# Recurrence phase: the tensor engine's waits for the score operands are moved into other matmul groups, and the third-last step is folded into the loop

A Trainium2 kernel in raw Bass, reviewed for correctness before it was run.

## The reference

~~~python
import numpy as np
import jax
import jax.numpy as jnp
def _softmax(x, axis=-1):
    return jax.nn.softmax(x, axis=axis)
def _gelu(x):
    return jax.nn.gelu(x, approximate=True)
def _silu(x):
    return jax.nn.silu(x)
def _sigmoid(x):
    return jax.nn.sigmoid(x)
def _layernorm(x, axis=-1, eps=1e-05):
    m = jnp.mean(x, axis=axis, keepdims=True)
    v = jnp.var(x, axis=axis, keepdims=True)
    return (x - m) / jnp.sqrt(v + eps)
def _scatter_add(tgt, idx, src, axis=0):
    return tgt.at[idx].add(src)
def _segment_sum(src, seg, n):
    return jax.ops.segment_sum(src, seg, n)
kernel_name = 'mk_macaron_d1_jaxref_r2_b5610b'
def setup_inputs(seed: int=0):
    np.random.seed(seed)
    _w = jnp.asarray
    def _L0_attn_setup():
        import jax, jax.numpy as jnp
        import numpy as np
        N_HIDDEN = 512
        N_HEADS = 16
        HEAD_DIM = N_HIDDEN // N_HEADS
        KERNEL = 4
        GN_EPS = 1e-05
        def _short_conv_1d(x, weight):
            F, K = weight.shape
            xp = jnp.pad(x, ((0, 0), (K - 1, 0), (0, 0)))
            shifts = jnp.stack([xp[:, i:i + x.shape[1], :] for i in range(K)], axis=-1)
            return jnp.sum(shifts * weight[None, None, :, :], axis=-1)
        key = jax.random.key(seed)
        ks = jax.random.split(key, 16)
        B, S = (4, 2048)
        H, Hd = (N_HEADS, N_HIDDEN)
        sc = 0.02
        inp = {'x': jax.random.normal(ks[0], (B, S, Hd), dtype=jnp.float32), 'Wq': jax.random.normal(ks[1], (Hd, Hd), dtype=jnp.float32) * sc, 'bq': jnp.zeros((Hd,), jnp.float32), 'Wk': jax.random.normal(ks[2], (Hd, Hd), dtype=jnp.float32) * sc, 'bk': jnp.zeros((Hd,), jnp.float32), 'Wv': jax.random.normal(ks[3], (Hd, Hd), dtype=jnp.float32) * sc, 'bv': jnp.zeros((Hd,), jnp.float32), 'q_conv': jax.random.normal(ks[4], (Hd, KERNEL), dtype=jnp.float32) * sc, 'k_conv': jax.random.normal(ks[5], (Hd, KERNEL), dtype=jnp.float32) * sc, 'v_conv': jax.random.normal(ks[6], (Hd, KERNEL), dtype=jnp.float32) * sc, 'Wa': jax.random.normal(ks[7], (Hd, H), dtype=jnp.float32) * sc, 'ba': jnp.zeros((H,), jnp.float32), 'Wb': jax.random.normal(ks[8], (Hd, H), dtype=jnp.float32) * sc, 'bb': jnp.zeros((H,), jnp.float32), 'Wg': jax.random.normal(ks[9], (Hd, Hd), dtype=jnp.float32) * sc, 'bg': jnp.zeros((Hd,), jnp.float32), 'gn_scale': jnp.ones((Hd,), jnp.float32), 'gn_bias': jnp.zeros((Hd,), jnp.float32), 'Wo': jax.random.normal(ks[10], (Hd, Hd), dtype=jnp.float32) * sc, 'bo': jnp.zeros((Hd,), jnp.float32)}
        return inp
    _L0_attn_in = _L0_attn_setup()
    def _L0_ffn_setup():
        import jax, jax.numpy as jnp
        import numpy as np
        DIM = 512
        def _reference_tuple_inner(x, W_r, W_k, W_v, mu_r, mu_k):
            B, T, C = x.shape
            x_prev = jnp.concatenate([jnp.zeros((B, 1, C), x.dtype), x[:, :-1, :]], axis=1)
            xr = mu_r * x + (1.0 - mu_r) * x_prev
            xk = mu_k * x + (1.0 - mu_k) * x_prev
            r = jax.nn.sigmoid(jnp.einsum('btc,dc->btd', xr, W_r))
            k = jnp.einsum('btc,dc->btd', xk, W_k)
            k_act = jnp.square(jax.nn.relu(k))
            out = r * jnp.einsum('btc,dc->btd', k_act, W_v)
            new_state = x[:, -1, :]
            return (out, new_state)
        key = jax.random.key(seed)
        ks = jax.random.split(key, 6)
        B, T, C = (8, 1024, DIM)
        x = jax.random.normal(ks[0], (B, T, C), dtype=jnp.float32)
        s = 1.0 / np.sqrt(C)
        W_r = jax.random.uniform(ks[1], (C, C), jnp.float32, -s, s)
        W_k = jax.random.uniform(ks[2], (C, C), jnp.float32, -s, s)
        W_v = jax.random.uniform(ks[3], (C, C), jnp.float32, -s, s)
        mu_r = jax.random.uniform(ks[4], (C,), jnp.float32)
        mu_k = jax.random.uniform(ks[5], (C,), jnp.float32)
        return {'x': x, 'W_r': W_r, 'W_k': W_k, 'W_v': W_v, 'mu_r': mu_r, 'mu_k': mu_k}
    _L0_ffn_in = _L0_ffn_setup()
    _d = {'L0_attn_x': _L0_attn_in['x'], 'L0_attn_Wq': _L0_attn_in['Wq'], 'L0_attn_bq': _L0_attn_in['bq'], 'L0_attn_Wk': _L0_attn_in['Wk'], 'L0_attn_bk': _L0_attn_in['bk'], 'L0_attn_Wv': _L0_attn_in['Wv'], 'L0_attn_bv': _L0_attn_in['bv'], 'L0_attn_q_conv': _L0_attn_in['q_conv'], 'L0_attn_k_conv': _L0_attn_in['k_conv'], 'L0_attn_v_conv': _L0_attn_in['v_conv'], 'L0_attn_Wa': _L0_attn_in['Wa'], 'L0_attn_ba': _L0_attn_in['ba'], 'L0_attn_Wb': _L0_attn_in['Wb'], 'L0_attn_bb': _L0_attn_in['bb'], 'L0_attn_Wg': _L0_attn_in['Wg'], 'L0_attn_bg': _L0_attn_in['bg'], 'L0_attn_gn_scale': _L0_attn_in['gn_scale'], 'L0_attn_gn_bias': _L0_attn_in['gn_bias'], 'L0_attn_Wo': _L0_attn_in['Wo'], 'L0_attn_bo': _L0_attn_in['bo'], 'L0_ffn_W_r': _L0_ffn_in['W_r'], 'L0_ffn_W_k': _L0_ffn_in['W_k'], 'L0_ffn_W_v': _L0_ffn_in['W_v'], 'L0_ffn_mu_r': _L0_ffn_in['mu_r'], 'L0_ffn_mu_k': _L0_ffn_in['mu_k']}
    _x0 = _d['L0_attn_x']
    _d['L0_attn_x'] = jax.random.normal(jax.random.fold_in(jax.random.key(seed), 1), (8, 1024, 512), dtype=_x0.dtype)
    del _x0
    return _d
def reference(L0_attn_x, L0_attn_Wq, L0_attn_bq, L0_attn_Wk, L0_attn_bk, L0_attn_Wv, L0_attn_bv, L0_attn_q_conv, L0_attn_k_conv, L0_attn_v_conv, L0_attn_Wa, L0_attn_ba, L0_attn_Wb, L0_attn_bb, L0_attn_Wg, L0_attn_bg, L0_attn_gn_scale, L0_attn_gn_bias, L0_attn_Wo, L0_attn_bo, L0_ffn_W_r, L0_ffn_W_k, L0_ffn_W_v, L0_ffn_mu_r, L0_ffn_mu_k):
    def _L0_attn_ref(x, Wq, bq, Wk, bk, Wv, bv, q_conv, k_conv, v_conv, Wa, ba, Wb, bb, Wg, bg, gn_scale, gn_bias, Wo, bo):
        import jax, jax.numpy as jnp
        import numpy as np
        N_HIDDEN = 512
        N_HEADS = 16
        HEAD_DIM = N_HIDDEN // N_HEADS
        KERNEL = 4
        GN_EPS = 1e-05
        def _short_conv_1d(x, weight):
            F, K = weight.shape
            xp = jnp.pad(x, ((0, 0), (K - 1, 0), (0, 0)))
            shifts = jnp.stack([xp[:, i:i + x.shape[1], :] for i in range(K)], axis=-1)
            return jnp.sum(shifts * weight[None, None, :, :], axis=-1)
        B, S, _ = x.shape
        h, d = (N_HEADS, HEAD_DIM)
        q = jax.nn.silu(_short_conv_1d(x @ Wq + bq, q_conv)).reshape(B, S, h, d)
        q = q / (jnp.linalg.norm(q, axis=-1, keepdims=True) + 1e-06)
        k = jax.nn.silu(_short_conv_1d(x @ Wk + bk, k_conv)).reshape(B, S, h, d)
        k = k / (jnp.linalg.norm(k, axis=-1, keepdims=True) + 1e-06)
        v = jax.nn.silu(_short_conv_1d(x @ Wv + bv, v_conv)).reshape(B, S, h, d)
        alpha = jax.nn.sigmoid(x @ Wa + ba)
        beta = jax.nn.sigmoid(x @ Wb + bb)
        out_gate = jax.nn.silu(x @ Wg + bg)
        qT = jnp.transpose(q, (1, 0, 2, 3))
        kT = jnp.transpose(k, (1, 0, 2, 3))
        vT = jnp.transpose(v, (1, 0, 2, 3))
        aT = jnp.transpose(alpha, (1, 0, 2))
        bT = jnp.transpose(beta, (1, 0, 2))
        def _step(Sst, inputs):
            q_t, k_t, v_t, a_t, b_t = inputs
            a = a_t[:, :, None, None]
            b = b_t[:, :, None, None]
            Sk = jnp.einsum('bhde,bhe->bhd', Sst, k_t)
            delta_gated = v_t - a_t[:, :, None] * Sk
            update = b * jnp.einsum('bhd,bhe->bhde', delta_gated, k_t)
            Sst = a * Sst + update
            o_t = jnp.einsum('bhde,bhe->bhd', Sst, q_t)
            return (Sst, o_t)
        S0 = jnp.zeros((B, h, d, d), dtype=x.dtype)
        _, outs = jax.lax.scan(_step, S0, (qT, kT, vT, aT, bT))
        outs = jnp.transpose(outs, (1, 0, 2, 3)).reshape(B, S, N_HIDDEN)
        g = outs.reshape(B, S, h, d)
        mu = jnp.mean(g, axis=(1, 3), keepdims=True)
        var = jnp.mean(jnp.square(g), axis=(1, 3), keepdims=True) - jnp.square(mu)
        g = (g - mu) * jax.lax.rsqrt(var + GN_EPS)
        y = g.reshape(B, S, N_HIDDEN) * gn_scale + gn_bias
        return out_gate * y @ Wo + bo
    def _L0_ffn_ref(x, W_r, W_k, W_v, mu_r, mu_k):
        import jax, jax.numpy as jnp
        import numpy as np
        DIM = 512
        def _reference_tuple_inner(x, W_r, W_k, W_v, mu_r, mu_k):
            B, T, C = x.shape
            x_prev = jnp.concatenate([jnp.zeros((B, 1, C), x.dtype), x[:, :-1, :]], axis=1)
            xr = mu_r * x + (1.0 - mu_r) * x_prev
            xk = mu_k * x + (1.0 - mu_k) * x_prev
            r = jax.nn.sigmoid(jnp.einsum('btc,dc->btd', xr, W_r))
            k = jnp.einsum('btc,dc->btd', xk, W_k)
            k_act = jnp.square(jax.nn.relu(k))
            out = r * jnp.einsum('btc,dc->btd', k_act, W_v)
            new_state = x[:, -1, :]
            return (out, new_state)
        return _reference_tuple_inner(x, W_r, W_k, W_v, mu_r, mu_k)[0]
    x = L0_attn_x
    x = x + 0.5 * _L0_ffn_ref(_layernorm(x, axis=-1), L0_ffn_W_r, L0_ffn_W_k, L0_ffn_W_v, L0_ffn_mu_r, L0_ffn_mu_k)
    x = x + _L0_attn_ref(_layernorm(x, axis=-1), L0_attn_Wq, L0_attn_bq, L0_attn_Wk, L0_attn_bk, L0_attn_Wv, L0_attn_bv, L0_attn_q_conv, L0_attn_k_conv, L0_attn_v_conv, L0_attn_Wa, L0_attn_ba, L0_attn_Wb, L0_attn_bb, L0_attn_Wg, L0_attn_bg, L0_attn_gn_scale, L0_attn_gn_bias, L0_attn_Wo, L0_attn_bo)
    x = x + 0.5 * _L0_ffn_ref(_layernorm(x, axis=-1), L0_ffn_W_r, L0_ffn_W_k, L0_ffn_W_v, L0_ffn_mu_r, L0_ffn_mu_k)
    return x
_drawn_inputs = setup_inputs
def setup_inputs(seed=0):
    import zlib
    import numpy as np
    out = dict(_drawn_inputs(seed))
    spreads = {'L0_attn_bq': (0.0, 0.8),
     'L0_attn_bk': (0.0, 0.8),
     'L0_attn_bv': (0.0, 0.8),
     'L0_attn_ba': (0.0, 2.0),
     'L0_attn_bb': (0.0, 0.8),
     'L0_attn_bg': (0.0, 0.8),
     'L0_attn_gn_scale': (1.0, 0.6),
     'L0_attn_gn_bias': (0.0, 0.742),
     'L0_attn_bo': (0.0, 0.1)}
    factors = {'L0_attn_Wa': 8.0, 'L0_attn_Wb': 8.0, 'L0_ffn_W_r': 3.182, 'L0_ffn_mu_r': 6.516}
    for name, (base, spread) in spreads.items():
        noise = np.random.default_rng([zlib.crc32(name.encode()), seed]).standard_normal(out[name].shape)
        drawn = base * np.exp(spread * noise) if base else spread * noise
        out[name] = jnp.asarray(drawn.astype(out[name].dtype))
    for name, factor in factors.items():
        out[name] = (out[name] * factor).astype(out[name].dtype)
    return out
~~~

## The kernel before

This version passed the check below.

Parts that the change does not touch are left out, as marked.

~~~python
from contextlib import ExitStack
import concourse.bass as bass
from concourse import mybir
F32 = mybir.dt.float32
F32R = mybir.dt.float32r
ALU = mybir.AluOpType
ACT = mybir.ActivationFunctionType
P = 128
C = 512
KT = C // P
B, S = 8, 1024
TOK = 512
NT = B * S // TOK
TPB = S // TOK
H, HD = 16, 32
HG = P // HD
CH = 32
NCH = S // CH
CPT = TOK // CH
TAPS = 4
LN_EPS = 1e-5
NQ, NK_, NV = range(3)
K_DECAY, K_BETA, K_QNORM, K_KNORM, K_QDECAY, K_KDECAY = range(6)
# ... lines 24 to 42 left out
def ffn_phase(nc, tag, src, dst, w_dram, mu_dram):
    with ExitStack() as ctx:
        def sb(name, shape, dt=F32):
            return ctx.enter_context(nc.sbuf_tensor(f"{tag}_{name}", shape, dt))
        def sem(name):
            return nc.alloc_semaphore(f"{tag}_{name}")
        W = {n: (sb(f"w{n}h", [P, KT, C], F32R), sb(f"w{n}l", [P, KT, C], F32R)) for n in "rkv"}
# ... lines 50 to 72 left out
        ps_mean = ctx.enter_context(nc.psum_tensor(f"{tag}_mean", [P, TOK], F32))
        ps_rstd = ctx.enter_context(nc.psum_tensor(f"{tag}_rstd", [P, TOK], F32))
        ring = [ctx.enter_context(nc.psum_tensor(f"{tag}_ring{n}", [P, TOK], F32)) for n in range(6)]
# ... lines 76 to 127 left out
        def _(dve):
            PER = 2
# ... lines 130 to 286 left out
        def _(pool):
# ... lines 288 to 304 left out
            build_identity(nc, pool, ident[:], ident_step)
            with pool.Fori(0, NT - 1) as t:
                slot(t, True)
            slot(NT - 1, False)
        @block.scalar
        def _(act):
# ... lines 311 to 376 left out
            high(0, "k", 1)
            with act.Fori(0, NT - 1) as t:
                slot(t, True)
            slot(NT - 1, False)
        @block.tensor
        def _(pe):
# ... lines 383 to 395 left out
            def project(t, n, nth, m, done):
# ... lines 397 to 399 left out
                if nth == 0:
                    if m == 0:
                        pe.wait_ge(relued, KT * t)
                    if m == 2:
                        pe.wait_ge(v_used, KT * t)
                elif m == 2:
                    pe.wait_ge(gated, KT * t + 2)
                product(nc, ring[(4 * nth + m) % 6][:], *W[n], m, mix_h[n], mix_l[n]).then_inc(done, 1)
# ... lines 408 to 412 left out
            def first_var():
                for i in range(2):
                    pe.wait_ge(squares0, i + 1)
                    for j in range(KT):
                        last = nc.tensor.matmul(ps_rstd[:, j:j + 1], half2[:, i, j * P:(j + 1) * P], mean_w[:, 0:1],
                                                start=(i == 0 and j == 0), stop=True, skip_group_check=True)
                last.then_inc(var_done, 1)
            def first_r():
# ... lines 421 to 461 left out
            slot(0, True, first=True)
            with pe.Fori(1, NT - 1) as t:
                slot(t, True)
            slot(NT - 1, False)
def attn_in_phase(nc, tag, src, streams, coeffs, last_decay, gate_dram, w_dram, wab_dram, bias_dram, ab_bias_dram, conv_dram):
    with ExitStack() as ctx:
        def sb(name, shape, dt=F32):
            return ctx.enter_context(nc.sbuf_tensor(f"{tag}_{name}", shape, dt))
        def pb(name):
            return ctx.enter_context(nc.psum_tensor(f"{tag}_ps_{name}", [P, TOK], F32))
        def sem(name):
            return nc.alloc_semaphore(f"{tag}_{name}")
        HROWS = slice(2 * H, 4 * H)
        BROWS = slice(4 * H, 6 * H)
        W = {n: (sb(f"w{n}h", [P, KT, C], F32R), sb(f"w{n}l", [P, KT, C], F32R)) for n in "qkvg"}
# ... lines 477 to 530 left out
        D_STEPS, D_UNITS, P_STEPS, P_UNITS = TAPS + 1, 8, 2 * TAPS, 4
        COEFF_DMAS = 16 * 7
# ... lines 533 to 541 left out
        def _(sp):
# ... lines 543 to 586 left out
            load_x(1)
            with sp.Fori(0, PAIRS - 1) as pair:
                for s in range(4):
                    slot(pair, s, True)
# ... lines 591 to 597 left out
        def _(dve):
# ... lines 599 to 732 left out
            bias_taps()
            with dve.Fori(0, NT // 2 - 1) as r:
                slot(2 * r, 0, 2)
                slot(2 * r + 1, 1, 2)
# ... lines 737 to 739 left out
        def _(pool):
# ... lines 741 to 749 left out
            def convolve(t, u):
                at = P_STEPS * (P_UNITS * t + u // 3)
                pad, out = padded[2], conv[2]
                def turn():
                    pool.sem_inc(pool_turns, 1)
                pool.wait_ge(biased, 12 * t + u + 1)
                turn()
# ... lines 757 to 775 left out
            weight_low("g")
            with pool.Fori(0, NT - 1) as t:
                slot(t, True)
            slot(NT - 1, False)
        @block.scalar
        def _(act):
# ... lines 782 to 787 left out
            def high(t, s):
                act.wait_ge(norm_step, t + 1)
                if not isinstance(t, int) or t > 1:
                    act.wait_ge(group_done, 16 * (t - 1))
                nc.scalar.activation(xh[s][:], xc[:], ACT.Copy).then_inc(x_high, 1)
# ... lines 793 to 804 left out
            def silu(t, u, more):
# ... lines 806 to 813 left out
                if j < 2:
                    act.wait_ge(silued, 12 * t + u + 1)
                    if u >= 4:
                        act.wait_ge(heads_summed, 8 * t + u - 3)
                    elif more:
                        act.wait_ge(halved2, t + 2)
                    else:
# ... lines 821 to 823 left out
            def slot(t, s, more):
# ... lines 825 to 827 left out
                for u in range(12):
# ... lines 829 to 831 left out
                    if u == 4:
# ... lines 833 to 836 left out
                        nc.scalar.activation(beta[HROWS, :], ps_ab[BROWS, :], ACT.Sigmoid,
                                             bias=ab_bias[BROWS, :]).then_inc(beta_ready, 1)
                    if more and u == 7:
                        deviation(t + 1)
                    if more and u == 10:
                        high(t + 1, 1 - s)
                act.wait_ge(heads_summed, 8 * t + 8)
# ... lines 844 to 855 left out
            act.wait_ge(ready, 1)
            act.sem_inc(gate_ready, KT)
            square(0)
            weight_high("v")
# ... lines 860 to 862 left out
            act.wait_ge(taps_ready, 1)
            with act.Fori(0, NT // 2 - 1) as r:
                slot(2 * r, 0, True)
                slot(2 * r + 1, 1, True)
# ... lines 867 to 869 left out
        def _(pe):
# ... lines 871 to 889 left out
            def slot(t, s, more):
# ... lines 891 to 894 left out
                for u in range(16):
                    j, m = divmod(u, KT)
                    if m == 0:
                        pe.wait_ge(w_split["qkvg"[j]], 1)
                    if more and u == 1:
                        mean(t + 1)
                    if u < 4:
# ... lines 902 to 907 left out
                    if 5 <= u < 13:
                        head_sums(t, u - 5)
                    if more and u == 7:
                        var(t + 1)
                    if more and u == 11:
                        spread_rstd(t + 1)
            pe.wait_ge(ready, 1)
            mean(0)
            var(0)
            spread_rstd(0)
            with pe.Fori(0, NT // 2 - 1) as r:
                slot(2 * r, 0, True)
                slot(2 * r + 1, 1, True)
            slot(NT - 2, 0, True)
            slot(NT - 1, 1, False)
DELTA, IN_BLOCK, OFF_BLOCK = range(3)
BLOCK = 4
PAIRS = B // 2
G = 2 * KT
def recurrence_masks():
    import numpy as np
    j, i = np.arange(P)[:, None] % CH, np.arange(CH)[None, :]
    kinds = [i == j, (i > j) & (i // BLOCK == j // BLOCK), (i > j) & (i // BLOCK != j // BLOCK)]
    return np.stack([np.tile(k, (1, G)) for k in kinds], axis=1).astype(np.float32)
def recurrence_phase(nc, tag, streams, coeffs, last_decay, masks_dram, o_all, parts):
    with ExitStack() as ctx:
        def sb(name, shape, dt=F32):
            return ctx.enter_context(nc.sbuf_tensor(f"{tag}_{name}", shape, dt))
        def pb(name, width):
            t = ctx.enter_context(nc.psum_tensor(f"{tag}_ps_{name}", [P, G * width * CH], F32))
            return t[:].rearrange("p (g w i) -> p g w i", g=G, i=CH)
        def sem(name):
            return nc.alloc_semaphore(f"{tag}_{name}")
# ... lines 941 to 968 left out
        early_loaded, late_loaded = [sem("early0"), sem("early1")], [sem("late0"), sem("late1")]
        qk_loaded, end_loaded = sem("qk"), sem("end_loaded")
        kb_ready, dmat_ready, dnorm_ready = sem("kb"), sem("dmat"), sem("dnorm")
        dpair_ready, kbt_ready, gqk_ready, kw_ready = sem("dpair"), sem("kbt"), sem("gqk"), sem("kw")
        scores_done, apair_ready, aint_ready, pt_ready, t2_ready = (
# ... lines 974 to 982 left out
        STEPS = NCH * PAIRS
        EARLY_LOADS, LATE_LOADS = 16 * (HG + 1), 16 * (HG + 1)
# ... lines 985 to 997 left out
                eng.dma_start(late[s][h * HD:(h + 1) * HD].rearrange("p k b g i -> p (k b) (g i)"),
                              coeff_rows(h, p, c, K_QDECAY, 2)).then_inc(late_loaded[s], 16)
            eng.dma_start(qkv[s][:].rearrange("p b s g i -> p b (s g i)"), chunk_rows(p, c)).then_inc(late_loaded[s], 16)
        def load_qk(eng, p, c):
            eng.dma_start(qk_pe[:].rearrange("p b s g i -> p b (s g i)"),
                          chunk_rows(p, c)[:, :, 0:2 * KT * CH]).then_inc(qk_loaded, 16)
        block = ctx.enter_context(nc.Block())
        @block.sync
        def _(sp):
            def load_early(p, c, s):
                for h in range(HG):
                    sp.dma_start(early[s][h * HD:(h + 1) * HD].rearrange("p k b g i -> p (k b) (g i)"),
                                 coeff_rows(h, p, c, K_DECAY, 4)).then_inc(early_loaded[s], 16)
                sp.dma_start(k_in[s][:].rearrange("p b g i -> p b (g i)"),
                             chunk_rows(p, c)[:, :, NK_ * KT * CH:(NK_ + 1) * KT * CH]).then_inc(early_loaded[s], 16)
            load_early(0, 0, 0)
            load_early(1, 0, 1)
            for m in (2, 3, 4):
                if m < 4:
                    sp.wait_ge(scores_done, m - 1)
                    load_qk(sp, m - 1, 0)
                sp.wait_ge(dnorm_ready, m - 1)
                load_early(m % PAIRS, m // PAIRS, m % 2)
            def slot(p, c):
                n = c * PAIRS + p
                more = (lambda ahead: not isinstance(n, int) or n + ahead < STEPS)
                if more(3):
                    sp.wait_ge(scores_done, n + 3)
                    sp.sem_inc(sp_turns, 1)
                    load_qk(sp, (p + 3) % PAIRS, c + (p + 3) // PAIRS)
                if more(2):
                    sp.wait_ge(zt_ready, n + 1)
                    sp.sem_inc(sp_turns, 1)
                    load_late(sp, (p + 2) % PAIRS, c + (p + 2) // PAIRS, p % 2)
                if more(5):
                    sp.wait_ge(dnorm_ready, n + 4)
                    sp.sem_inc(sp_turns, 1)
                    load_early((p + 5) % PAIRS, c + (p + 5) // PAIRS, (p + 1) % 2)
            with sp.Fori(0, NCH - 2) as c:
                for p in range(PAIRS):
                    slot(p, c)
            for c in (NCH - 2, NCH - 1):
                for p in range(PAIRS):
                    slot(p, c)
        @block.gpsimd
        def _(pool):
            mul = ALU.mult
            def scale(m, s, loads):
                pool.wait_ge(early_loaded[s], EARLY_LOADS * loads)
                if not isinstance(m, int) or m > 0:
                    pool.wait_ge(scores_done, m)
                    pool.wait_ge(kbt_ready, m)
                nc.gpsimd.tensor_tensor(kb[:], k_in[s][:].rearrange("p b g i -> p (b g) i"),
                                        early[s][:, K_BETA].rearrange("p b g i -> p (b g) i"), mul).then_inc(kb_ready, 1)
            def scale_more(m, s, s4):
                pool.wait_ge(dmat_ready, m + 1)
                if not isinstance(m, int) or m > 0:
                    pool.wait_ge(pt_ready, m)
                nc.gpsimd.tensor_tensor(d_norm[:], dmat[:].unsqueeze(1).to_broadcast(pair),
                                        early[s][:, K_QNORM:K_KNORM + 1].rearrange("p k b g i -> p k (b g) i"),
                                        mul).then_inc(dnorm_ready, 1)
                pool.wait_ge(dnorm_ready, m + 1)
                if not isinstance(m, int) or m > 0:
                    pool.wait_ge(apair_ready, m)
                nc.gpsimd.tensor_tensor(d_pair[:], d_norm[:, 1].unsqueeze(1).to_broadcast(pair),
                                        masks[:, IN_BLOCK:OFF_BLOCK + 1, :].rearrange("p w (g i) -> p w g i", i=CH),
                                        mul).then_inc(dpair_ready, 1)
                pool.wait_ge(kbt_ready, m + 1)
                if not isinstance(m, int) or m > 3:
                    pool.wait_ge(kwp_ready, m - 3)
                nc.gpsimd.tensor_tensor(kwp_next[s4][:, 0], kb_t[:], dmat[:, :, CH - 1:CH].to_broadcast(tile), mul).then_inc(kw_ready, 1)
            def first_inverse(m):
                pool.wait_ge(apair_ready, m + 1)
                if not isinstance(m, int) or m > 0:
                    pool.wait_ge(tf_ready, m)
                nc.gpsimd.tensor_tensor(tg[:, 0], masks[:, DELTA, :].rearrange("p (g i) -> p g i", i=CH), a_pair[:, 0],
                                        ALU.subtract).then_inc(t2_ready, 1)
            def decay_state(n, p, c):
                pool.wait_ge(state_ready, n)
                nc.gpsimd.tensor_tensor(s_decayed[:].rearrange("p (b g) i -> p b g i", b=2), state[:, 2 * p:2 * p + 2],
                                        end_decay[:, :, 2 * p:2 * p + 2, bass.ds(c, 1)].rearrange("p g b c -> p b g c")
                                        .to_broadcast([P, 2, KT, CH]), mul).then_inc(sdec_ready, 1)
            def decay_qk(m, s, loads):
                pool.wait_ge(late_loaded[s], LATE_LOADS * loads)
                if not isinstance(m, int) or m > 0:
                    pool.wait_ge(read_done, m)
                nc.gpsimd.tensor_tensor(gqk[:].rearrange("p w (b g) i -> p w b (g i)", b=2),
                                        qkv[s][:, :, NQ:NK_ + 1].rearrange("p b w g i -> p w b (g i)"),
                                        late[s][:].rearrange("p w b g i -> p w b (g i)"),
                                        mul).then_inc(gqk_ready, 1)
            scale(0, 0, 1)
            pool.wait_ge(masks_loaded, 16)
            scale_more(0, 0, 0)
            scale(1, 1, 1)
            first_inverse(0)
            scale_more(1, 1, 1)
            decay_qk(0, 0, 1)
            first_inverse(1)
            scale(2, 0, 2)
            scale_more(2, 0, 2)
            pool.wait_ge(state_zero, 1)
            pool.wait_ge(end_loaded, 16 * HG)
            def slot(p, c):
                n = c * PAIRS + p
                more = (lambda ahead: not isinstance(n, int) or n + ahead < STEPS)
                if more(3):
                    scale(n + 3, (p + 1) % 2, c * 2 + (p + 3) // 2 + 1)
                if more(2):
                    first_inverse(n + 2)
                decay_state(n, p, c)
                if more(1):
                    decay_qk(n + 1, (p + 1) % 2, c * 2 + (p + 1) // 2 + 1)
                if more(3):
                    scale_more(n + 3, (p + 1) % 2, (p + 3) % PAIRS)
            with pool.Fori(0, NCH - 1) as c:
                for p in range(PAIRS):
                    slot(p, c)
            for p in range(PAIRS):
                slot(p, NCH - 1)
        @block.vector
        def _(dve):
            tr = nc.vector.transpose
            def scans(m, s, loads):
                dve.wait_ge(early_loaded[s], EARLY_LOADS * loads)
                if not isinstance(m, int) or m > 0:
                    dve.wait_ge(kw_ready, m)
                    dve.wait_ge(dnorm_ready, m)
                nc.vector.tensor_tensor_scan(dmat[:].rearrange(flat), early[s][:, K_DECAY].rearrange("p b g i -> p (b g i)"),
                                             masks[:, DELTA, :], 0.0, ALU.mult, ALU.add).then_inc(dmat_ready, 1)
                dve.wait_ge(kb_ready, m + 1)
                tr(kb_t[:], kb[:]).then_inc(kbt_ready, 1)
            def triangles(m, s):
                dve.wait_ge(scores_done, m + 1)
                dve.wait_ge(dpair_ready, m + 1)
                if not isinstance(m, int) or m > 0:
                    dve.wait_ge(a_squared, m)
                    dve.wait_ge(g_ready, m)
                    dve.wait_ge(t2_ready, m)
# ... lines 1136 to 1156 left out
            def after_a(m):
                dve.wait_ge(a_squared, m + 1)
                if not isinstance(m, int) or m > 0:
                    dve.wait_ge(tg_done, m)
                    dve.wait_ge(tf_ready, m)
                tr(a2_t[:], ps_a[:, :, 0, :]).then_inc(a2t_ready, 1)
                nc.vector.tensor_tensor(tg[:, 1], a_pair[:, 1], ps_a[:, :, 1, :], ALU.subtract).then_inc(g_ready, 1)
            def after_f(m):
                dve.wait_ge(f_squared, m + 1)
                if not isinstance(m, int) or m > 0:
                    dve.wait_ge(f2_squared, m)
                    dve.wait_ge(y2_ready, m)
                nc.vector.tensor_tensor(yf[:, 0], tf[:, 0], ps_f[:, :, 0, :], ALU.subtract).then_inc(y1_ready, 1)
                tr(f2_t[:], ps_f[:, :, 1, :]).then_inc(f2t_ready, 1)
            def after_tg(m):
                dve.wait_ge(tg_done, m + 1)
                dve.wait_ge(t2_ready, m + 1)
                dve.wait_ge(g_ready, m + 1)
                if not isinstance(m, int) or m > 0:
                    dve.wait_ge(f_squared, m)
                    dve.wait_ge(y1_ready, m)
# ... lines 1178 to 1180 left out
            def after_f2(m):
                dve.wait_ge(f2_squared, m + 1)
                if not isinstance(m, int) or m > 0:
                    dve.wait_ge(f4_done, m)
                tr(f4_t[:], ps_f2[:, :, 1, :]).then_inc(f4t_ready, 1)
                dve.wait_ge(y1_ready, m + 1)
                if not isinstance(m, int) or m > 0:
                    dve.wait_ge(inv_ready, m)
                nc.vector.tensor_tensor(y2[:], yf[:, 0], ps_f2[:, :, 0, :], ALU.add).then_inc(y2_ready, 1)
            def turn_state(n, p):
                if not isinstance(n, int) or n > 1:
                    dve.wait_ge(state_ready, n - 1)
                    dve.wait_ge(read_done, n)
# ... lines 1194 to 1201 left out
            def first_stats(b, gs):
                dve.wait_ge(o_ready, STEPS - PAIRS + b // 2 + 1)
                for g in gs:
                    for half in range(TPB):
# ... lines 1206 to 1219 left out
            def slot(p, c):
                n = c * PAIRS + p
                more = (lambda ahead: not isinstance(n, int) or n + ahead < STEPS)
                if more(2):
                    triangles(n + 2, (p + 2) % PAIRS)
# ... lines 1225 to 1236 left out
                if more(1):
                    after_f2(n + 1)
                    turn_state(n + 1, (p + 1) % PAIRS)
                    new_state(n, p)
            with dve.Fori(0, NCH - 1) as c:
                for p in range(PAIRS):
                    slot(p, c)
# ... lines 1244 to 1246 left out
        def _(act):
            def f_square(m):
                act.wait_ge(f2t_ready, m + 1)
                if not isinstance(m, int) or m > 0:
                    act.wait_ge(f2_squared, m)
                nc.scalar.activation(yf[:, 1], ps_f[:, :, 1, :], ACT.Copy).then_inc(f2_ready, 1)
# ... lines 1253 to 1260 left out
            def write_terms(m, s):
                if not isinstance(m, int) or m > 0:
                    act.wait_ge(wrote, m)
                act.wait_ge(kw_ready, m + 1)
# ... lines 1265 to 1269 left out
            for h in range(HG):
                act.dma_start(end_decay[h * HD:(h + 1) * HD].rearrange("p g b c -> p (g b c)"),
                              last_decay[h].rearrange("g n -> (g n)").unsqueeze(0).to_broadcast([HD, B * NCH * KT])).then_inc(end_loaded, 16)
            load_late(act, 1, 0, 1)
            write_terms(0, 0)
            f_square(0)
            def slot(p, c):
                n = c * PAIRS + p
                more = not isinstance(n, int) or n + 1 < STEPS
                if more:
                    f_square(n + 1)
                update(n)
                output(n, p, c)
                if more:
                    write_terms(n + 1, (p + 1) % PAIRS)
            with act.Fori(0, NCH - 1) as c:
                for p in range(PAIRS):
                    slot(p, c)
            for p in range(PAIRS):
                slot(p, NCH - 1)
        @block.tensor
        def _(pe):
            def per_head(out, lhs_t, rhs, done, firsts=(0,)):
                pe.sem_inc(pe_turns, 1)
                for g in range(G):
                    for h in range(HG):
                        rows = slice(h * HD, (h + 1) * HD)
                        last = nc.tensor.matmul(out(rows, g), lhs_t(rows, g), rhs(rows, g), start=g in firsts,
                                                stop=True, skip_group_check=True)
                last.then_inc(done, 1)
            def scores_operands(m):
                pe.wait_ge(qk_loaded, 16 * (m + 1))
                pe.wait_ge(kb_ready, m + 1)
            def scores(m):
                per_head(lambda r, g: ps_scores[r, g, :, :], lambda r, g: kb[r, g, :],
                         lambda r, g: qk_pe[r, g // KT, :, g % KT, :], scores_done)
            def a_square(m):
                pe.wait_ge(aint_ready, m + 1)
                per_head(lambda r, g: ps_a[r, g, :, :], lambda r, g: a_in_t[r, g, :], lambda r, g: a_pair[r, :, g, :], a_squared)
            def blocks(m):
                pe.wait_ge(t2_ready, m + 1)
                pe.wait_ge(g_ready, m + 1)
                per_head(lambda r, g: ps_tg[r, g, :, :], lambda r, g: a2_t[r, g, :], lambda r, g: tg[r, :, g, :], tg_done)
            def f_square(m):
                pe.wait_ge(ft_ready, m + 1)
                if not isinstance(m, int) or m > 0:
                    pe.wait_ge(f2_ready, m)
                per_head(lambda r, g: ps_f[r, g, :, :], lambda r, g: f_t[r, g, :], lambda r, g: tf[r, :, g, :], f_squared)
            def f_fourth(m):
                pe.wait_ge(f2_ready, m + 1)
                per_head(lambda r, g: ps_f2[r, g, :, :], lambda r, g: f2_t[r, g, :], lambda r, g: yf[r, :, g, :], f2_squared)
            def inverse(n):
                pe.wait_ge(y2_ready, n + 1)
                pe.wait_ge(u_ready, n)
                per_head(lambda r, g: ps_end[r, g, 0, :], lambda r, g: f4_t[r, g, :], lambda r, g: y2[r, g, :], f4_done)
            def from_state(n):
                pe.wait_ge(gqk_ready, n + 1)
                if isinstance(n, int) and n == 0:
                    pe.wait_ge(state_t_ready, 1)
                pe.wait_ge(state_ready, n)
                per_head(lambda r, g: ps_chain[r, g, 1:3, :], lambda r, g: state_t[r, g, :], lambda r, g: gqk[r, :, g, :],
                         read_done, firsts=(0, KT))
            def solve(n):
                pe.wait_ge(z_ready, n + 1)
                per_head(lambda r, g: ps_end[r, g, 1, :], lambda r, g: inv_t[r, g, :], lambda r, g: z[r, g, :], solved)
            def into_state(n):
                pe.wait_ge(u_ready, n + 1)
                per_head(lambda r, g: ps_chain[r, g, 0:2, :], lambda r, g: u[r, g, :], lambda r, g: kwp[r, :, g, :], wrote,
                         firsts=())
            scores_operands(0)
            scores(0)
            a_square(0)
            scores_operands(1)
            pe.wait_ge(pt_ready, 1)
            scores(1)
            blocks(0)
            a_square(1)
            f_square(0)
            blocks(1)
            f_fourth(0)
            pe.wait_ge(state_t_ready, 1)
            scores_operands(2)
            def slot(n):
                more = (lambda ahead: not isinstance(n, int) or n + ahead < STEPS)
                if more(2):
                    scores(n + 2)
                inverse(n)
                from_state(n)
                if more(2):
                    a_square(n + 2)
                if more(1):
                    f_square(n + 1)
                solve(n)
                if more(2):
                    blocks(n + 2)
                if more(1):
                    f_fourth(n + 1)
                if more(3):
                    scores_operands(n + 3)
                into_state(n)
            with pe.Fori(0, STEPS - 3) as n:
                slot(n)
            slot(STEPS - 3)
            slot(STEPS - 2)
            slot(STEPS - 1)
def attn_out_phase(nc, tag, o_all, parts, gate_dram, src, dst, wo_dram, vec_dram):
    with ExitStack() as ctx:
        def sb(name, shape, dt=F32):
            return ctx.enter_context(nc.sbuf_tensor(f"{tag}_{name}", shape, dt))
        def sem(name):
            return nc.alloc_semaphore(f"{tag}_{name}")
        RING = 7
        XS = 6
        w_hi, w_lo = sb("w_hi", [P, KT, C], F32R), sb("w_lo", [P, KT, C], F32R)
        gate = [sb(f"gate{s}", [P, KT, TOK]) for s in range(2)]
        high = [sb(f"high{s}", [P, KT, TOK], F32R) for s in range(2)]
        low = [sb(f"low{s}", [P, KT, TOK], F32R) for s in range(2)]
        x = sb("x", [P, XS, TOK])
        vec = sb("vec", [P, 3, KT])
        head_mean = sb("head_mean", [P, P])
        moments = sb("moments", [P, KT, 2])
        head = sb("head", [P, KT, 2])
        m2, var, std, rstd, mu_scale = (sb(n, [P, KT]) for n in ("m2", "var", "std", "rstd", "mu_scale"))
        scale, shift = sb("scale", [P, B, KT]), sb("shift", [P, B, KT])
        ps_head = ctx.enter_context(nc.psum_tensor(f"{tag}_ps_head", [P, TOK], F32))
        ring = [ctx.enter_context(nc.psum_tensor(f"{tag}_ring{n}", [P, TOK], F32)) for n in range(RING)]
        w_loaded, w_split, ready, pool_step = sem("w_loaded"), sem("w_split"), sem("ready"), sem("pool_step")
        gate_loaded = [sem("gate_loaded0"), sem("gate_loaded1")]
        vec_loaded = sem("vec_loaded")
        gate0_loaded = [sem(f"gate0_loaded{j}") for j in range(2)]
        x_loaded, stored = [sem(f"x_loaded{s}") for s in range(XS)], [sem(f"stored{s}") for s in range(XS)]
        stat_step, partial_done, head_summed, rooted, scaled = (
            sem("stat_step"), sem("partial_done"), sem("head_summed"), sem("rooted"), sem("scaled"))
# ... lines 1403 to 1408 left out
        def _(sp):
# ... lines 1410 to 1425 left out
            for n in range(KT * NT):
                if n % KT == 0 and n // KT + 3 < NT:
                    sp.wait_ge(gated, n + 2 * KT)
                    load_gate(n // KT + 3)
                sp.wait_ge(added, n + 1)
                sp.dma_start(dst[n // KT, :, n % KT, :], x[:, n % XS, :]).then_inc(stored[n % XS], 16)
                if 0 < n and n - 1 + XS < KT * NT:
                    sp.wait_ge(stored[(n - 1) % XS], 16 * ((n - 1) // XS + 1))
                    load_x(n - 1 + XS)
# ... lines 1435 to 1437 left out
        def _(dve):
            STEPS = 11
# ... lines 1440 to 1443 left out
            def aggregate(b):
                if b > 0:
                    dve.wait_ge(partial_done, (KT - 1) * b)
                    dve.wait_ge(stat_step, STEPS * b + 1)
                    dve.wait_ge(head_summed, b)
                for g in range(KT):
                    last = nc.vector.bn_aggr(moments[:, g, :], parts[:, g, :, :].rearrange("p a s -> p (a s)"))
                last.then_inc(stat_step, 1)
                dve.wait_ge(stat_step, STEPS * b + 2)
                nc.vector.tensor_tensor(m2[:], moments[:, :, 0], moments[:, :, 0], ALU.mult).then_inc(stat_step, 1)
                dve.wait_ge(stat_step, STEPS * b + 3)
                nc.vector.tensor_tensor(moments[:, :, 1], moments[:, :, 1], m2[:], ALU.add).then_inc(stat_step, 1)
            def head_variance(b):
                dve.wait_ge(head_summed, b + 1)
                nc.vector.tensor_copy(head[:].rearrange("p g s -> p (g s)"), ps_head[:, 0:2 * KT]).then_inc(stat_step, 1)
                dve.wait_ge(stat_step, STEPS * b + 5)
                nc.vector.tensor_tensor(m2[:], head[:, :, 0], head[:, :, 0], ALU.mult).then_inc(stat_step, 1)
                dve.wait_ge(stat_step, STEPS * b + 6)
                nc.vector.tensor_tensor(var[:], head[:, :, 1], m2[:], ALU.subtract).then_inc(stat_step, 1)
                dve.wait_ge(stat_step, STEPS * b + 7)
                nc.vector.tensor_scalar_add(var[:], var[:], 1e-5).then_inc(stat_step, 1)
            def head_scale(b):
                dve.wait_ge(rooted, b + 1)
                nc.vector.reciprocal(rstd[:], std[:]).then_inc(stat_step, 1)
                dve.wait_ge(stat_step, STEPS * b + 9)
                nc.vector.tensor_tensor(scale[:, b, :], rstd[:], vec[:, 0, :], ALU.mult).then_inc(stat_step, 1)
                dve.wait_ge(stat_step, STEPS * b + 10)
                nc.vector.tensor_tensor(mu_scale[:], head[:, :, 0], scale[:, b, :], ALU.mult).then_inc(stat_step, 1)
                dve.wait_ge(stat_step, STEPS * b + 11)
                nc.vector.tensor_tensor(shift[:, b, :], vec[:, 1, :], mu_scale[:], ALU.subtract).then_inc(scaled, 1)
            def split_low(t, g):
# ... lines 1475 to 1479 left out
            def finish(t, m):
# ... lines 1481 to 1483 left out
                nc.vector.scalar_tensor_tensor(out=x[:, n % XS, :], in0=ring[n % RING][:], scalar=vec[:, 2, m:m + 1],
                                               in1=x[:, n % XS, :], op0=ALU.add, op1=ALU.add).then_inc(added, 1)
            dve.sem_inc(stat_step, 1)
            aggregate(0)
            head_variance(0)
# ... lines 1489 to 1501 left out
            for t in range(NT):
                b, s = divmod(t, TPB)
                for m in range(KT):
                    if t + 1 < NT:
                        split_low(t + 1, m)
                    if t == 0:
                        partial(2, m)
                    elif m < 2 and b + 3 - (s == 0) < B:
                        partial(b + 3 - (s == 0), m + 2 * (s == 0))
                    if b + 2 < B and s == 0 and m == (KT - 1 if t == 0 else 1):
                        aggregate(b + 2)
                    if b + 2 < B and s == 1 and m == 2:
                        head_variance(b + 2)
                    if b + 2 < B and s == 1 and m == 3:
                        head_scale(b + 2)
                    finish(t, m)
        @block.gpsimd
        def _(pool):
# ... lines 1520 to 1527 left out
            for t in range(NT):
                if t > 0:
                    pool.wait_ge(gate_loaded[t % 2], 16 * ((t + 1) // 2))
                for g in range(KT):
                    if t == 0 and g % 2 == 0:
                        pool.wait_ge(gate0_loaded[g // 2], 16)
                    pool.wait_ge(normed, KT * t + g + 1)
# ... lines 1535 to 1537 left out
        def _(act):
# ... lines 1539 to 1558 left out
            for t in range(NT):
                b, s = divmod(t, TPB)
                for g in range(KT):
                    if t + 2 < NT:
                        norm(t + 2, g)
                    if t + 1 < NT:
                        split(t + 1, g)
                if s == 1 and b + 2 < B:
                    root(b + 2)
        @block.tensor
        def _(pe):
# ... lines 1570 to 1590 left out
            for t in range(1, NT):
                b, s = divmod(t, TPB)
                pe.wait_ge(low_ready, KT * t + KT)
                for m in range(KT):
                    project(t, m)
                    if s == 1 and m == 0 and b + 2 < B:
                        head_stats(b + 2)
def macaron_block(nc, x, masks, ffn_w, ffn_mu, attn_w, wab, attn_bias, ab_bias, taps, wo, out_vec, out):
    x1 = nc.dram_tensor("x1", [NT, P, KT, TOK], F32).ap()
    x2 = nc.dram_tensor("x2", [NT, P, KT, TOK], F32).ap()
    gate = nc.dram_tensor("gate", [NT, P, KT, TOK], F32).ap()
    streams = nc.dram_tensor("streams", [B * NCH, P, 3 * KT * CH], F32).ap()
    coeffs = nc.dram_tensor("coeffs", [PAIRS, NCH, 6, 2, H, CH], F32).ap()
    last_decay = nc.dram_tensor("last_decay", [HG, KT, B * NCH], F32).ap()
    with nc.cleanup_on_exit():
        ffn_phase(nc, "ffn1", x, x1, ffn_w, ffn_mu)
    with nc.cleanup_on_exit():
        attn_in_phase(nc, "ain", x1, streams, coeffs, last_decay, gate, attn_w, wab, attn_bias, ab_bias, taps)
    with nc.sbuf_tensor("o_all", [P, B, KT, S], F32) as o_all, nc.sbuf_tensor("parts", [P, KT, TPB, 6], F32) as parts:
        with nc.cleanup_on_exit():
            recurrence_phase(nc, "rec", streams, coeffs, last_decay, masks, o_all, parts)
        with nc.cleanup_on_exit():
            attn_out_phase(nc, "aout", o_all, parts, gate, x1, x2, wo, out_vec)
    with nc.cleanup_on_exit():
        ffn_phase(nc, "ffn2", x2, out, ffn_w, ffn_mu)
def kernel(**inputs):
    import numpy as np
    import concourse.bacc as bacc
    from concourse.bass_utils import run_bass_kernel_spmd
    a = {name: np.asarray(value) for name, value in inputs.items()}
# ... lines 1621 to 1643 left out
    d = {name: nc.dram_tensor(name, v.shape, mybir.dt.from_np(v.dtype), kind="ExternalInput").ap() for name, v in arrays.items()}
    out = nc.dram_tensor("out", [NT, P, KT, TOK], F32, kind="ExternalOutput").ap()
# ... lines 1646 to 1652 left out
~~~

## The change

The tensor engine used to wait for the next step's `qk_pe` and `kb` in a separate `scores_operands` call. The change attaches the `qk_loaded` wait to `f_fourth` and the `kb_ready` wait to `into_state`, which already run late in each slot, so that `scores` starts the next slot with its operands known to be ready. The loop now also covers step `STEPS - 3`. To let that trip's look-ahead waits pass, the sync queue and the Pool engine add one closing increment each to `qk_loaded` and `kb_ready`.

~~~diff
--- before.py
+++ after.py
@@ -1024,8 +1024,10 @@
                 if more(3):
                     sp.wait_ge(scores_done, n + 3)
                     sp.sem_inc(sp_turns, 1)
                     load_qk(sp, (p + 3) % PAIRS, c + (p + 3) // PAIRS)
+                elif n + 3 == STEPS:
+                    sp.sem_inc(qk_loaded, 16)
                 if more(2):
                     sp.wait_ge(zt_ready, n + 1)
                     sp.sem_inc(sp_turns, 1)
                     load_late(sp, (p + 2) % PAIRS, c + (p + 2) // PAIRS, p % 2)
@@ -1101,8 +1103,10 @@
                 n = c * PAIRS + p
                 more = (lambda ahead: not isinstance(n, int) or n + ahead < STEPS)
                 if more(3):
                     scale(n + 3, (p + 1) % 2, c * 2 + (p + 3) // 2 + 1)
+                elif n + 3 == STEPS:
+                    pool.sem_inc(kb_ready, 1)
                 if more(2):
                     first_inverse(n + 2)
                 decay_state(n, p, c)
                 if more(1):
@@ -1296,12 +1300,12 @@
                         rows = slice(h * HD, (h + 1) * HD)
                         last = nc.tensor.matmul(out(rows, g), lhs_t(rows, g), rhs(rows, g), start=g in firsts,
                                                 stop=True, skip_group_check=True)
                 last.then_inc(done, 1)
-            def scores_operands(m):
-                pe.wait_ge(qk_loaded, 16 * (m + 1))
-                pe.wait_ge(kb_ready, m + 1)
             def scores(m):
+                if isinstance(m, int) and m < 3:
+                    pe.wait_ge(qk_loaded, 16 * (m + 1))
+                    pe.wait_ge(kb_ready, m + 1)
                 per_head(lambda r, g: ps_scores[r, g, :, :], lambda r, g: kb[r, g, :],
                          lambda r, g: qk_pe[r, g // KT, :, g % KT, :], scores_done)
             def a_square(m):
                 pe.wait_ge(aint_ready, m + 1)
@@ -1316,8 +1320,10 @@
                     pe.wait_ge(f2_ready, m)
                 per_head(lambda r, g: ps_f[r, g, :, :], lambda r, g: f_t[r, g, :], lambda r, g: tf[r, :, g, :], f_squared)
             def f_fourth(m):
                 pe.wait_ge(f2_ready, m + 1)
+                if not isinstance(m, int) or m < STEPS - 2:
+                    pe.wait_ge(qk_loaded, 16 * (m + 3))
                 per_head(lambda r, g: ps_f2[r, g, :, :], lambda r, g: f2_t[r, g, :], lambda r, g: yf[r, :, g, :], f2_squared)
             def inverse(n):
                 pe.wait_ge(y2_ready, n + 1)
                 pe.wait_ge(u_ready, n)
@@ -1333,23 +1339,22 @@
                 pe.wait_ge(z_ready, n + 1)
                 per_head(lambda r, g: ps_end[r, g, 1, :], lambda r, g: inv_t[r, g, :], lambda r, g: z[r, g, :], solved)
             def into_state(n):
                 pe.wait_ge(u_ready, n + 1)
+                if not isinstance(n, int) or n + 3 < STEPS:
+                    pe.wait_ge(kb_ready, n + 4)
                 per_head(lambda r, g: ps_chain[r, g, 0:2, :], lambda r, g: u[r, g, :], lambda r, g: kwp[r, :, g, :], wrote,
                          firsts=())
-            scores_operands(0)
             scores(0)
             a_square(0)
-            scores_operands(1)
             pe.wait_ge(pt_ready, 1)
             scores(1)
             blocks(0)
             a_square(1)
             f_square(0)
             blocks(1)
             f_fourth(0)
             pe.wait_ge(state_t_ready, 1)
-            scores_operands(2)
             def slot(n):
                 more = (lambda ahead: not isinstance(n, int) or n + ahead < STEPS)
                 if more(2):
                     scores(n + 2)
@@ -1363,14 +1368,11 @@
                 if more(2):
                     blocks(n + 2)
                 if more(1):
                     f_fourth(n + 1)
-                if more(3):
-                    scores_operands(n + 3)
                 into_state(n)
-            with pe.Fori(0, STEPS - 3) as n:
+            with pe.Fori(0, STEPS - 2) as n:
                 slot(n)
-            slot(STEPS - 3)
             slot(STEPS - 2)
             slot(STEPS - 1)
 def attn_out_phase(nc, tag, o_all, parts, gate_dram, src, dst, wo_dram, vec_dram):
     with ExitStack() as ctx:
~~~

## The check

The check is the build for the chip, then a run in the instruction-level simulator with its race detector on. The run must end, and the outputs must be finite and agree with the reference within bounds. The ways it can end:

A. it passes
B. a data race: two accesses to the same memory (SBUF, PSUM or DRAM) that nothing orders, a PSUM bank conflict among them
C. a semaphore race: a wait that different increments can meet, or an increment or clear that is not ordered with a wait and can change what the wait sees
D. deadlock or hang: instructions wait on each other for ever, whether the build finds the cycle, the simulator stops, or the run times out
E. NaN or inf turns up in an output or on the way
F. wrong values: finite, but they differ from the reference by more than the check allows
G. a read of memory that was never written or still holds another tile's data, or an access out of bounds
H. the build refuses the kernel: no space, an operand or instruction that the hardware rules do not allow, or a check of the builder such as low-precision accumulation
I. the chip stops the program with an error

## The review, before the run

The constants are NCH = 32, PAIRS = 4 and STEPS = 128.

**Wait targets.** In slot n, `f_fourth(n + 1)` waits for `qk_loaded` at 16·(n+4), and `into_state(n)` waits for `kb_ready` at n+4. Both are the targets of the old `scores_operands(n + 3)`. The loop now runs n = 0..125. Trip 125 therefore asks for 16·129 = 2064 and 129, while the real loads and scales give only 2048 and 128. The extra increments at n = 125 (c = 31, p = 1, both Python ints) supply the rest. Slots 126 and 127 skip both waits, so the totals balance.

**Deadlock.** The `qk_loaded` wait now precedes `f_fourth(n+1)`. Load n+3 needs `scores_done` at n+3, which comes from the first group of the same slot. The earlier sync waits (`zt_ready` n, `dnorm_ready` n+3) belong to slot n-1 work. In the prologue, `f_fourth(0)` asks for 48, and load 2 needs only `scores(1)` and `dnorm_ready` 1. No cycle is visible.

**`kb_ready` closing increment.** Pool reaches slot 125 after `scale_more(127)`, which contains `pool.wait_ge(kbt_ready, m + 1)` with value 128. That transpose on the Vector engine waited for `kb_ready` 128. The increment to 129 is therefore ordered after the real one, and the wait for 128 in `into_state(124)` can be met only by `scale(127)`. Safe.

**`qk_loaded` closing increment: the least trusted place.** The sync queue runs this sequence at the end:
- n = 124: `wait_ge(scores_done, 127)`, then `load_qk` for step 127, whose DMA takes the semaphore from 2032 to 2048.
- n = 124: `wait_ge(zt_ready, 125)`, then `load_late`.
- n = 125: `sp.sem_inc(qk_loaded, 16)`, with no further wait.

Issuing a DMA does not wait for its completion, and nothing here waits for load 127. `zt_ready` 125 appears to come from step 124's state read, which needs `from_state(124)` but not `qk_pe` of step 127.

On the tensor engine, the guard for step 127 is `pe.wait_ge(qk_loaded, 16 * (m + 3))` in `f_fourth(125)`, slot 124, with value 2048. Two unordered sources can meet it: 2032 plus the DMA's 16, or 2032 plus the queue's 16. In the second case `scores(127)` reads `qk_pe` while its load is in flight.

The Trainium skill's page "DMA: Bandwidth & Descriptors" warns of the same arithmetic when completions sharing one semaphore fill each other's count. Before the change this could not happen. Each load waited for the `scores` that had consumed the previous load, so one increment source was outstanding at a time.

A DMA of about 2 µs probably lands before the slot reaches `f_fourth`, so the simulated numbers may well be right. The ambiguity remains for the race detector.

**First trip.** The guard in `scores` is `isinstance(m, int) and m < 3`, but `scores(2)` is called from the loop with a symbolic n, so it emits no wait. Its `qk` operand is covered by `f_fourth(0)`. Its `kb` operand lost the explicit `kb_ready` 3.

It is still ordered if the Vector prologue runs `scans(2)`, which waits for `kb_ready` 3, before it signals `state_t_ready`. PE waits for that signal just before the loop. In the visible slot, `turn_state` comes near the end, which makes this order likely, but the prologue lines are not shown. If the order is otherwise, `kb` is a data race at the first trip.

**Unchanged and safe.** PSUM targets, start flags, operand shapes and arithmetic are untouched. Both moved waits still precede the next slot's `scores`.

Chances: A 10%, B 17%, C 66%, D 2%, E 1%, F 2%, G 1%, H 1%, I 0%.

Forecast: C

## The result

The version failed with a semaphore race.

~~~text
SemaphoreRace: PE (I-6450) waits for semaphore $109 rec_qk >= 2048, which can be met by SP (I-5020) (incremented it to 2048) and also by SP (I-5028) (incremented it to 2064): on hardware the wait may pass after either.
~~~

## The repair

A later version passed the same check. Against the failing version:

~~~diff
--- before.py
+++ after.py
@@ -1020,18 +1020,19 @@
                 load_early(m % PAIRS, m // PAIRS, m % 2)
             def slot(p, c):
                 n = c * PAIRS + p
                 more = (lambda ahead: not isinstance(n, int) or n + ahead < STEPS)
                 if more(3):
                     sp.wait_ge(scores_done, n + 3)
                     sp.sem_inc(sp_turns, 1)
                     load_qk(sp, (p + 3) % PAIRS, c + (p + 3) // PAIRS)
                 elif n + 3 == STEPS:
+                    sp.wait_ge(qk_loaded, 16 * STEPS)
                     sp.sem_inc(qk_loaded, 16)
                 if more(2):
                     sp.wait_ge(zt_ready, n + 1)
                     sp.sem_inc(sp_turns, 1)
                     load_late(sp, (p + 2) % PAIRS, c + (p + 2) // PAIRS, p % 2)
                 if more(5):
                     sp.wait_ge(dnorm_ready, n + 4)
                     sp.sem_inc(sp_turns, 1)
                     load_early((p + 5) % PAIRS, c + (p + 5) // PAIRS, (p + 1) % 2)
~~~

## Why

**The fault.** The loop now runs to `STEPS - 2`, so the PE also executes trip 125 with a symbolic n. In that trip `f_fourth(126)` carries `pe.wait_ge(qk_loaded, 16 * (m + 3))` with value 16·129 = 2064. There are only 128 loads of `qk_pe`, worth 2048, so the change adds `sp.sem_inc(qk_loaded, 16)` on the sync queue under `elif n + 3 == STEPS`, that is at n = 125. Nothing orders this increment after the last load has completed.

**Order of events.** The sync queue reaches the end like this:

1. At n = 124 it waits for `scores_done` 127 and issues `load_qk` for step 127. That DMA brings the semaphore from 2032 to 2048 when it completes.
2. Still at n = 124, it waits for `zt_ready` 125 and issues `load_late`. The `more(5)` branch is off, since 129 is not below 128.
3. At n = 125 the `elif` branch adds 16, with no wait of its own.

Issuing a DMA does not wait for it, and `zt_ready` says nothing about that transfer.

On the PE, the wait for 2048 is the one in `f_fourth(125)`, since 16·(125 + 3) = 2048. It runs in slot 124. It is the only guard on `qk_pe` for `scores(127)`, the first group of slot 125.

Two increments can meet it: 2032 plus the DMA's 16, or 2032 plus the queue's 16. The message names these two, I-5020 (to 2048) and I-5028 (to 2064), against the PE wait I-6450. The recorded values show that in the simulated order the DMA counted first. The report is about the order that is not guaranteed.

Before the change, each `load_qk` in the slots was issued after the `scores` that had already waited for the previous load. One increment was therefore outstanding at a time. The closing increment broke that rule.

**The repair.** It adds one line, `sp.wait_ge(qk_loaded, 16 * STEPS)`, in front of the closing increment. The value is 2048, and at that point only the load of step 127 can bring the semaphore there. The closing increment now comes after that completion in the queue's own order. So 2048 means that the data has landed, and 2064 can come only from the closing increment.

This is a cure and not a silencing: the missing order now exists in the program. It adds no cycle. The awaited DMA is already issued, and the wait just before it was for `scores_done` 127, which `scores(126)` gives at the head of slot 124.

The rest of the change is untouched by the repair and passed with it. That includes the closing `pool.sem_inc(kb_ready, 1)`, which is ordered after the real 128th increment. `scale_more(127)` waits for `kbt_ready` 128, and the Vector engine signals that only after its own wait for `kb_ready` 128. It also includes the missing explicit `kb_ready` wait before `scores(2)`.

**Not settled.** The evidence does not show which line orders `kb` before `scores(2)`. It shows only that the repaired version passed. How much time separates the last load's completion from the closing increment is not shown either.

## On a chip

It could do harm: if the closing increment arrives before the last load has landed, `scores(127)` may read `qk_pe` too early, and the last step's scores may then be silently wrong. That rests on the code and on the Trainium skill's page "DMA: Bandwidth & Descriptors", by which a wait on a shared semaphore can pass on other increments before the data has landed. No chip run is shown, and the load has at least the span from the end of `scores(126)` to `zt_ready` 125 to finish, so the harm may be rare.

## The review in hindsight

The review was right in cause and letter. The deciding step was to list the sync queue's last instructions in order and notice `sp.sem_inc(qk_loaded, 16)`, "with no further wait", after a DMA that had only been issued. It then put the two sums side by side, "2032 plus the DMA's 16, or 2032 plus the queue's 16", at the 2048 wait in `f_fourth(125)`. The tool names the same pair.

It also separated the two closing increments correctly. `kb_ready` was cleared through the chain over `kbt_ready` 128, and the repair left that increment alone.

The data race over `kb` at `scores(2)`, which the review held possible, was not reported. The repaired version passes without an added wait there, although the lines that order it are not shown.

## What to carry to other kernels

When a closing increment is added so that the last trips of a loop can pass a look-ahead wait, check more than the total. Ask which increments can still be outstanding at each earlier wait. An increment on the queue that issued a DMA is not ordered after that DMA's completion by queue order alone, so let the queue wait for the full real count before adding to the same semaphore. Check each padded semaphore separately: here the `kb_ready` padding was already ordered by another wait and the `qk_loaded` padding was not.
